# Item-sequence encoder: filter layers, tanh attention and a mixture of experts

A Trainium2 kernel in raw Bass, and a series of changes to it. Each change is traced through the code, then its result is given.

The kernel gathers item embeddings into `X`, runs two layers of a matmul filter and a feed-forward block, then an attention phase and a mixture of experts, each phase in its own set of SBUF and PSUM tensors. In the attention phase the vector, scalar and tensor engines each run their own `main(g)`, which walks two pairs `p` and eight heads `h`, with the step number `n = p * HEADS + h`. The last layer's feed-forward is, from group `AHEAD` on, threaded through the same loop, two groups ahead, in slots `k = b * HEADS + h`. The bank `PU` is reused in turn for the transposed input, the value products, the transposed output and one constant column. Semaphores that count up a fixed number of times per pair, step or group order the engines, and most of the SBUF buffers for a pair exist twice.

## The inputs

The reference program's inputs, by name, type and shape:

~~~text
x: int32 [64, 200]
L0_tok_item_emb: float32 [50001, 64]
L0_tok_pos_emb: float32 [200, 64]
L0_tok_ln0_w: float32 [64]
L0_tok_ln0_b: float32 [64]
L0_tok_cw: float32 [2, 101, 64, 2]
L0_tok_fln_w: float32 [2, 64]
L0_tok_fln_b: float32 [2, 64]
L0_tok_d1_w: float32 [2, 64, 256]
L0_tok_d1_b: float32 [2, 256]
L0_tok_d2_w: float32 [2, 256, 64]
L0_tok_d2_b: float32 [2, 64]
L0_tok_iln_w: float32 [2, 64]
L0_tok_iln_b: float32 [2, 64]
L0_attn_Wq: float32 [64, 512]
L0_attn_Wk: float32 [64, 512]
L0_attn_Wv: float32 [64, 512]
L0_attn_Wo: float32 [512, 64]
L0_ffn_Wr: float32 [64, 8]
L0_ffn_br: float32 [8]
L0_ffn_ln_g: float32 [8, 64]
L0_ffn_ln_b: float32 [8, 64]
L0_ffn_W1: float32 [8, 64, 256]
L0_ffn_b1: float32 [8, 256]
L0_ffn_W2: float32 [8, 256, 64]
L0_ffn_b2: float32 [8, 64]
~~~

## The kernel

This version passes the check below. Parts that the changes do not touch are left out, as marked.

~~~python
from contextlib import ExitStack
import concourse.bass as bass
from concourse import mybir
F32 = mybir.dt.float32
F16 = mybir.dt.float16
I32 = mybir.dt.int32
ALU = mybir.AluOpType
ACT = mybir.ActivationFunctionType
AX_X = mybir.AxisListType.X
RMAX = bass.bass_isa.ReduceOp.max
BATCH = 64
SEQ = 200
HID = 64
DFF = 256
HEADS = 8
EXPERTS = 8
EDIM = 256
LAYERS = 2
P = 128
S = SEQ // 2
TILES = 2 * BATCH
GT = 8
GROUPS = TILES // GT
NC = GT // 2 * S
PT_ = 4
PAIRS = BATCH // 2
AHEAD = 2
NBIN = SEQ // 2 + 1
LAGS = SEQ + S
CH = 4
CSTEPS = HID // CH
EPS_TOK = 1e-12
EPS_LN = 1e-5
# ... lines 34 to 39 left out
def first(g):
    return isinstance(g, int) and g == 0
# ... lines 42 to 62 left out
def build(nc, x, emb, pos, ln0_w, ln0_b, cw, fln_w, fln_b, d1_w, d1_b, d2_w, d2_b, iln_w, iln_b,
# ... lines 64 to 67 left out
    def sem(name):
        if name not in names:
            names[name] = ctx.enter_context(nc.semaphore(name))
        return names[name]
    def sb(stack, name, shape, dt=F32):
        return stack.enter_context(nc.sbuf_tensor(name, shape, dt))
    def pb(stack, name, shape, dt=F32):
        return stack.enter_context(nc.psum_tensor(name, shape, dt))
    zs = ExitStack()
    with ctx:
        X = sb(ctx, "X", [P, TILES, HID])
        EYE = sb(ctx, "EYE", [P, P])
        NHALF, PHALF = sb(ctx, "NHALF", [P, GT]), sb(ctx, "PHALF", [P, GT])
        EPS_T, EPS_L = sb(ctx, "EPS_T", [P, GT]), sb(ctx, "EPS_L", [P, GT])
# ... lines 82 to 85 left out
        BSUM = sb(ctx, "BSUM", [P, HID])
        FW = sb(ctx, "FW", [P, LAYERS])
        FB = sb(ctx, "FB", [P, LAYERS])
        LASTW = sb(ctx, "LASTW", [S, HID])
        LASTB = sb(ctx, "LASTB", [S, HID])
        CBIAS = sb(ctx, "CBIAS", [S, LAYERS, HID])
        AS = sb(ctx, "AS", [P, HEADS, HID], F16)
        BS = sb(ctx, "BS", [P, HEADS, HID], F16)
        W1S = sb(ctx, "W1S", [P, EXPERTS, EDIM], F16)
        WRS = sb(ctx, "WRS", [P, EXPERTS], F16)
# ... lines 96 to 98 left out
        BR = sb(ctx, "BR", [S, EXPERTS])
        SEL = sb(ctx, "SEL", [P, EXPERTS, HID], F16)
        IOTA = sb(ctx, "IOTA", [S, EXPERTS])
        MX = sb(ctx, "MX", [P, 4])
        SC = sb(ctx, "SC", [P, 4])
        with ExitStack() as st:
            IDX = sb(st, "IDX", [S, TILES], I32)
            POS = sb(st, "POS", [S, 2, HID])
            CWT = sb(st, "CWT", [NBIN, LAYERS, HID, 2])
            DRE = sb(st, "DRE", [NBIN, LAYERS, LAGS])
            DIM = sb(st, "DIM", [NBIN, LAYERS, LAGS])
            GAIN = sb(st, "GAIN", [HID, LAYERS])
            GB = sb(st, "GB", [S, LAYERS, HID])
            CW0 = sb(st, "CW0", [S, LAYERS, HID, 2])
            KERN = sb(st, "KERN", [HID, LAYERS, LAGS])
            WX = sb(st, "WX", [HID, 3, HEADS * HID])
            WXT = sb(st, "WXT", [HID, 3, HEADS, 2, HID])
            WO = sb(st, "WO", [HID, HEADS, HID])
            AN = sb(st, "AN", [P, HEADS, HID])
            BN = sb(st, "BN", [P, HEADS, HID])
            W1N = sb(st, "W1N", [P, EXPERTS, EDIM])
            W1R = sb(st, "W1R", [HID, EXPERTS, EDIM])
            LG = sb(st, "LG", [P, EXPERTS])
            LB = sb(st, "LB", [HID, EXPERTS])
            WRN = sb(st, "WRN", [P, EXPERTS])
            MXP = sb(st, "MXP", [P, 4])
            INV = sb(st, "INV", [P, 4])
            KP = pb(st, "KP", [HID, LAYERS, 512])
            TP = pb(st, "TP", [HID, 3, HEADS, HID])
            AP_ = pb(st, "AP_", [P, HEADS, HID])
            BP_ = pb(st, "BP_", [P, HEADS, HID])
            B1P = pb(st, "B1P", [P, EXPERTS, 2])
            LOADS = {}
            NEWTON = 15
            SUM, CEN, SQ = ([sb(st, f"n_{n}{i}", shape) for i in range(2)] for n, shape in
                            (("SUM", [S, GT]), ("CEN", [S, GT, HID]), ("SQ", [S, GT, HID])))
            SS, RS, RT = (sb(st, f"n_{n}", [S, GT]) for n in ("SS", "RS", "RT"))
# ... lines 136 to 192 left out
            @block.gpsimd
            def _(pool):
                pool.wait_ge(sem("ids_loaded"), 16)
                for t in range(TILES):
                    nc.gpsimd.indirect_dma_start(
                        X[0:S, t, :], None, emb, bass.IndirectOffsetOnAxis(ap=IDX[:, t:t + 1], axis=0)
                    ).then_inc(sem(f"gathered{t // GT}"), 16)
                    if t == 7 * GT:
                        pool.wait_ge(sem("maxima"), 4)
                        nc.gpsimd.partition_all_reduce(MX[:], MXP[:], P, RMAX).then_inc(sem("max_all"), 1)
                for g in range(GROUPS):
                    pool.wait_ge(sem(f"gathered{g}"), 16 * GT)
            @block.scalar
            def _(act):
                act.wait_ge(sem("wx_transposed"), 1)
                for i in range(3):
                    for d in range(2):
                        nc.scalar.copy(WXT[:, i, :, d, :], TP[:, i, :, :]).then_inc(sem("wxt_ready"), 1)
                for g in range(GROUPS):
                    act.wait_ge(sem("n_cen"), g + 1)
                    nc.scalar.activation(SQ[g % 2][:], CEN[g % 2][:], ACT.Square, scale=HID ** -0.5).then_inc(sem("n_sq"), 1)
# ... lines 214 to 283 left out
                def centre(g, b):
                    dve.wait_ge(sem(f"gathered{g}"), 16 * GT)
                    xg = X[0:S, g * GT:(g + 1) * GT, :]
                    xv = xg.rearrange("s (b u) h -> s b u h", u=2)
                    nc.vector.tensor_tensor(xv, xv, POS[:].unsqueeze(1).broadcast_to([S, GT // 2, 2, HID]),
                                            ALU.add).then_inc(sem("pos_added"), 1)
                    dve.wait_ge(sem("pos_added"), g + 1)
                    nc.vector.reduce_sum(SUM[b][:], xg, AX_X).then_inc(sem("n_sum"), 1)
                    dve.wait_ge(sem("n_sum"), g + 1)
                    nc.vector.scalar_tensor_tensor(CEN[b][:], SUM[b][:].unsqueeze(2).broadcast_to([S, GT, HID]),
                                                   -1.0 / HID, xg, ALU.mult, ALU.add).then_inc(sem("n_cen"), 1)
# ... lines 295 to 316 left out
        Z = sb(zs, "Z", [P, TILES, HID])
        for l in range(LAYERS):
            with ExitStack() as lay:
                with ExitStack() as st:
                    NT = 4
                    T = [sb(st, f"T{l}_{i}", [S, CH, SEQ]) for i in range(NT)]
                    YP = [pb(st, f"YP{l}_{i}", [S, CH, TILES]) for i in range(NT)]
# ... lines 324 to 326 left out
                    def _(sp):
                        def load(g, b):
                            need(sp, sem("conv_mm"), cb + g - NT + 1 if not isinstance(g, int) or g >= NT else 0)
                            src = bass.AP(tensor=kern_dram.tensor,
                                          offset=(l * HID + g * CH) * LAGS, ap=[[1, S], [LAGS, CH], [1, SEQ]])
                            sp.dma_start(T[b][:], src).then_inc(sem(f"filter_loaded{b}"), 16)
                        for g in range(CSTEPS):
                            load(g, g % NT)
# ... lines 335 to 351 left out
                    def _(dve):
                        def store(g, b):
                            dve.wait_ge(sem("conv_mm"), cb + g + 1)
                            nc.vector.tensor_tensor(
                                Z[0:S, :, g * CH:(g + 1) * CH].rearrange("s t c -> s c t"), YP[b][:],
                                CBIAS[:, l, g * CH:(g + 1) * CH].unsqueeze(2).broadcast_to([S, CH, TILES]),
                                ALU.add).then_inc(sem("conv_out"), 1)
                        for g in range(CSTEPS):
                            store(g, g % NT)
                with ExitStack() as st:
                    def two(name, shape, dt=F32):
                        return [sb(st, f"{name}{l}_{i}", shape, dt) for i in range(2)]
                    SUM, SS, RS = two("f_SUM", [S, 2, GT]), two("f_SS", [S, 2, GT]), two("f_RS", [S, 2, GT])
                    CEN, SQ = two("f_CEN", [S, 2, GT, HID]), two("f_SQ", [S, 2, GT, HID])
                    XN = two("f_XN", [S, GT, HID])
                    XT = two("f_XT", [P, NC])
                    G = two("f_G", [P, 2, 2, NC])
                    R = two("f_R", [P, NC])
                    HB = two("f_HB", [S, GT, HID])
                    PT = pb(st, f"f_PT{l}", [P, 512])
                    PH = [pb(st, f"f_PH{l}_{i}", [P, 512]) for i in range(4)]
                    PY = [pb(st, f"f_PY{l}_{i}", [P, 512]) for i in range(2)]
                    PR = pb(st, f"f_PR{l}", [S, GT, HID])
# ... lines 375 to 380 left out
                        def centre(k, src, g, b):
                            nc.vector.reduce_sum(SUM[b][:, k, :], src, AX_X).then_inc(sem(f"f_sum{k}"), 1)
                            dve.wait_ge(sem(f"f_sum{k}"), gb + g + 1)
                            nc.vector.scalar_tensor_tensor(
                                CEN[b][:, k], SUM[b][:, k, :].unsqueeze(2).broadcast_to([S, GT, HID]),
                                -1.0 / HID, src, ALU.mult, ALU.add).then_inc(sem(f"f_cen{k}"), 1)
                        def squares(k, g, b):
                            dve.wait_ge(sem(f"f_sq{k}"), gb + g + 1)
                            nc.vector.reduce_sum(SS[b][:, k, :], SQ[b][:, k], AX_X).then_inc(sem(f"f_ss{k}"), 1)
                        def scale(k, g, b, out_):
                            dve.wait_ge(sem(f"f_rs{k}"), gb + g + 1)
                            nc.vector.tensor_tensor(out_, CEN[b][:, k], RS[b][:, k, :].unsqueeze(2).broadcast_to([S, GT, HID]),
                                                    ALU.mult).then_inc(sem(f"f_norm{k}"), 1)
# ... lines 394 to 424 left out
                    def _(act):
                        def square(k, g, b):
                            act.wait_ge(sem(f"f_cen{k}"), gb + g + 1)
                            nc.scalar.activation(SQ[b][:, k], CEN[b][:, k], ACT.Square, scale=HID ** -0.5).then_inc(sem(f"f_sq{k}"), 1)
                        def affine(g, b):
                            act.wait_ge(sem("f_xt"), gb + g + 1)
                            if late(g):
                                act.wait_ge(sem("f_r"), gb + g - 1)
                            nc.scalar.activation(XT[b][:], PT[:, 0:NC], ACT.Identity, bias=FB[:, l:l + 1],
                                                 scale=FW[:, l:l + 1]).then_inc(sem("f_xt_sb"), 1)
# ... lines 435 to 444 left out
                    @block.gpsimd
                    def _(pool):
                        def rstd(k, g, b):
                            pool.wait_ge(sem(f"f_ss{k}"), gb + g + 1)
                            nc.gpsimd.tensor_tensor(RS[b][:, k, :], SS[b][:, k, :], EPS_T[0:S, :], ALU.add).then_inc(sem(f"f_var{k}"), 1)
                            pool.wait_ge(sem(f"f_var{k}"), gb + g + 1)
                            nc.gpsimd.tensor_tensor(RS[b][:, k, :], RS[b][:, k, :], NHALF[0:S, 0:GT],
                                                    ALU.pow).then_inc(sem(f"f_rs{k}"), 1)
                        pipelined(pool, count, 2, [(lambda g, b: rstd(0, g, b), 0), (lambda g, b: rstd(1, g, b), 2)])
# ... lines 454 to 480 left out
                        def transpose_out(g, b):
                            pe.wait_ge(sem("f_r"), gb + g + 1)
                            if not first(g):
                                pe.wait_ge(sem("f_cen1"), gb + g)
                            for p in range(GT // 2):
                                last = nc.tensor.transpose(PR[:, 2 * p:2 * p + 2, :], R[b][:, p * S:(p + 1) * S],
                                                           EYE[:])
                            last.then_inc(sem("f_rt"), 1)
                        pipelined(pe, count, 2, [(transpose_in, 1), (transpose_out, 2), (up, 1), (down, 1)])
        with ExitStack() as st:
            def two(name, shape, dt=F32):
                return [sb(st, f"{name}_{i}", shape, dt) for i in range(2)]
            SUM, SS, RS = two("a_SUM", [S, PT_]), two("a_SS", [S, PT_]), two("a_RS", [S, PT_])
            CEN, SQ, XN = two("a_CEN", [S, PT_, HID]), two("a_SQ", [S, PT_, HID]), two("a_XN", [S, PT_, 2, HID])
            H2, L2 = two("a_H2", [P, NC], F16), two("a_L2", [P, NC], F16)
            U = two("a_U", [S, PT_, HEADS, HID])
            TS = two("a_TS", [P, 2, NC], F16)
            AT = two("a_AT", [S, 2, NC])
            RO = two("a_RO", [P, SEQ])
            XS = two("a_XS", [P, 2])
            CB = two("a_CB", [P, 1])
            PU = pb(st, "a_PU", [P, 512])
            PT = PU
# ... lines 504 to 508 left out
            PF = pb(st, "x_PF", [P, 512])
            PFR = PF[0:S, :].rearrange("s (t h) -> s t h", h=HID)
            L1 = LAYERS - 1
            PTT = pb(st, "a_PTT", [P, 512])
            PO = pb(st, "a_PO", [P, 512])
            PS = [pb(st, f"a_PS{i}", [P, 2, 512]) for i in range(2)]
            block = st.enter_context(nc.Block())
            def exists(p):
                return not isinstance(p, int) or 0 <= p < PAIRS
            def tiles_of(p):
                return X[0:S, ds(p * PT_, PT_), :]
            def grouped(eng, begin, main):
                begin()
                main(0)
                with eng.Fori(1, GROUPS - AHEAD) as g:
                    main(g)
                for g in range(GROUPS - AHEAD, GROUPS):
                    main(g)
            def fed(g):
                return not isinstance(g, int) or g + AHEAD < GROUPS
            @block.vector
            def _(dve):
                def centre(p, b):
                    nc.vector.reduce_sum(SUM[b][:], tiles_of(p), AX_X).then_inc(sem("a_sum"), 1)
                    dve.wait_ge(sem("a_sum"), p + 1)
                    nc.vector.scalar_tensor_tensor(CEN[b][:], SUM[b][:].unsqueeze(2).broadcast_to([S, PT_, HID]),
                                                   -1.0 / HID, tiles_of(p), ALU.mult, ALU.add).then_inc(sem("a_cen"), 1)
                def squares(p, b):
                    dve.wait_ge(sem("a_sq"), p + 1)
                    nc.vector.reduce_sum(SS[b][:], SQ[b][:], AX_X).then_inc(sem("a_ss"), 1)
                def scale(p, b):
                    dve.wait_ge(sem("a_rs"), p + 1)
                    if late(p):
                        dve.wait_ge(sem("a_xt"), p - 1)
                    nc.vector.tensor_tensor(XN[b][:], CEN[b][:].unsqueeze(2).broadcast_to([S, PT_, 2, HID]),
                                            RS[b][:].unsqueeze(2).unsqueeze(3).broadcast_to([S, PT_, 2, HID]),
                                            ALU.mult).then_inc(sem("a_norm"), 1)
                def low(p, b):
                    dve.wait_ge(sem("a_h2"), 2 * p + 2)
                    nc.vector.tensor_tensor(L2[b][:], PT[:, 0:NC], H2[b][:], ALU.subtract).then_inc(sem("a_l2"), 1)
                def values(p, b, i):
                    dve.wait_ge(sem("a_u"), p * PT_ + i + 1)
                    nc.vector.tensor_copy(U[b][:, i, :, :].rearrange("s h d -> s (h d)"),
                                          PU[0:S, :]).then_inc(sem("a_u_sb"), 1)
                def query_low(n, h):
                    own, other = slice((h % 2) * HID, (h % 2 + 1) * HID), slice((1 - h % 2) * HID, (2 - h % 2) * HID)
                    ts = TS[h // 2 % 2]
                    dve.wait_ge(sem("a_tcast"), n + 1)
                    nc.vector.tensor_tensor(ts[other, h % 2, :], PTT[own, 0:NC], ts[own, h % 2, :],
                                            ALU.subtract).then_inc(sem("a_tlow"), 1)
                def feed_forward(g, k):
                    v = nc.vector
                    zg = Z[0:S, ds((g + AHEAD) * GT, GT), :]
                    xg = X[0:S, ds((g + AHEAD) * GT, GT), :]
                    def wide(t):
                        return t.unsqueeze(2).broadcast_to([S, GT, HID])
                    if k in (0, 10):
                        i = k // 10
# ... lines 567 to 577 left out
                    if k in (3, 13):
                        i = k // 10
                        dve.wait_ge(sem(f"x_rs{i}"), g + 1)
                        v.tensor_tensor((fXN, fHB)[i][:], fCEN[:, i], wide(fRS[:, i, :]), ALU.mult).then_inc(sem(f"x_norm{i}"), 1)
                    if k == 9:
                        dve.wait_ge(sem("x_y"), g + 1)
                        v.scalar_tensor_tensor(fR[:], PF[:, 0:NC], D2B[:, L1:L1 + 1], fXT[:], ALU.add,
                                               ALU.add).then_inc(sem("x_r"), 1)
                    if k == 14:
                        dve.wait_ge(sem("x_norm1"), g + 1)
                        v.tensor_tensor(fHB[:], fHB[:], LASTW[:].unsqueeze(1).broadcast_to([S, GT, HID]),
                                        ALU.mult).then_inc(sem("x_w"), 1)
                    if k == 15:
                        dve.wait_ge(sem("x_w"), g + 1)
                        v.tensor_tensor(xg, fHB[:], LASTB[:].unsqueeze(1).broadcast_to([S, GT, HID]),
                                        ALU.add).then_inc(sem("x_b"), 1)
                def constant(p, b):
                    dve.wait_ge(sem("a_c"), p + 1)
                    nc.vector.tensor_scalar(CB[b][:], PU[:, 2 * P:2 * P + 1], SC[:, 1:2], None, ALU.mult).then_inc(sem("a_cb"), 1)
                def add(p):
                    dve.wait_ge(sem("a_ot"), p + 1)
                    xv = tiles_of(p).rearrange("s (b u) d -> s u b d", u=2)
                    nc.vector.tensor_tensor(xv, xv, PU[0:S, 0:2 * P].rearrange("s (u b d) -> s u b d", u=2, b=2),
                                            ALU.add).then_inc(sem("a_added"), 1)
                def begin():
                    centre(0, 0)
                    squares(0, 0)
                    scale(0, 0)
                    low(0, 0)
                    for i in range(PT_):
                        values(0, 0, i)
                    query_low(0, 0)
                    query_low(1, 1)
                def main(g):
                    for b in range(2):
                        p = 2 * g + b
                        nxt, nb = p + 1, 1 - b
                        for h in range(HEADS):
                            n = p * HEADS + h
                            if h < HEADS - 2 or exists(nxt):
                                query_low(n + 2, (h + 2) % HEADS)
                            if h == 2:
                                constant(p, b)
                            if h == 2 and exists(p - 1):
                                add(p - 1)
                            if exists(nxt):
                                if h == 0:
                                    if b and not first(g):
                                        dve.wait_ge(sem("x_b"), g)
                                    centre(nxt, nb)
                                if h == 1:
                                    squares(nxt, nb)
                                if h == 2:
                                    scale(nxt, nb)
                                if h == 4:
                                    low(nxt, nb)
                                if h >= 4:
                                    values(nxt, nb, h - 4)
                            if fed(g):
                                feed_forward(g, b * HEADS + h)
                grouped(dve, begin, main)
                add(PAIRS - 1)
            @block.gpsimd
            def _(pool):
                def rstd(p, b):
                    pool.wait_ge(sem("a_ss"), p + 1)
                    nc.gpsimd.tensor_tensor(RS[b][:], SS[b][:], EPS_L[0:S, 0:PT_], ALU.add).then_inc(sem("a_var"), 1)
                    pool.wait_ge(sem("a_var"), p + 1)
                    nc.gpsimd.tensor_tensor(RS[b][:], RS[b][:], NHALF[0:S, 0:PT_], ALU.pow).then_inc(sem("a_rs"), 1)
                def feed_forward(g, i):
                    pool.wait_ge(sem(f"x_ss{i}"), g + 1)
                    nc.gpsimd.tensor_tensor(fRS[:, i, :], fSS[:, i, :], EPS_T[0:S, :], ALU.add).then_inc(sem(f"x_var{i}"), 1)
                    pool.wait_ge(sem(f"x_var{i}"), g + 1)
                    nc.gpsimd.tensor_tensor(fRS[:, i, :], fRS[:, i, :], NHALF[0:S, :], ALU.pow).then_inc(sem(f"x_rs{i}"), 1)
                def main(g):
                    for b in range(2):
                        if exists(2 * g + b + 1):
                            rstd(2 * g + b + 1, 1 - b)
                        if fed(g):
                            feed_forward(g, b)
                grouped(pool, lambda: rstd(0, 0), main)
            @block.scalar
            def _(act):
                def square(p, b):
                    act.wait_ge(sem("a_cen"), p + 1)
                    nc.scalar.activation(SQ[b][:], CEN[b][:], ACT.Square, scale=HID ** -0.5).then_inc(sem("a_sq"), 1)
                def high(p, b):
                    act.wait_ge(sem("a_xt"), p + 1)
                    for bb in range(2):
                        cols = slice(bb * SEQ, (bb + 1) * SEQ)
                        nc.scalar.activation(H2[b][:, cols], PT[:, cols], ACT.Identity,
                                             accum_out=XS[b][:, bb:bb + 1]).then_inc(sem("a_h2"), 1)
                def query_high(pair, h):
# ... lines 671 to 673 left out
                def feed_forward(g, k):
                    if k in (0, 10):
                        i = k // 10
                        act.wait_ge(sem(f"x_cen{i}"), g + 1)
                        nc.scalar.activation(fSQ[:, i], fCEN[:, i], ACT.Square, scale=HID ** -0.5).then_inc(sem(f"x_sq{i}"), 1)
                    if k == 4:
                        act.wait_ge(sem("x_xt"), g + 1)
                        nc.scalar.activation(fXT[:], PF[:, 0:NC], ACT.Identity, bias=FB[:, L1:L1 + 1],
                                             scale=FW[:, L1:L1 + 1]).then_inc(sem("x_xt_sb"), 1)
                    if 5 <= k <= 8:
                        i = k - 5
                        act.wait_ge(sem("x_h"), 4 * g + i + 1)
                        nc.scalar.activation(fG[:, i, :], PF[:, 0:NC], ACT.Gelu,
                                             bias=D1B[:, L1, i % 2:i % 2 + 1]).then_inc(sem("x_g"), 1)
                def tanh(n, k):
# ... lines 689 to 691 left out
                    nc.scalar.activation(AT[k][:], PS[k][0:S, :, 0:NC], ACT.Tanh,
                                         scale=SC[0:S, 0:1]).then_inc(sem("a_tanh"), 1)
                def relu(p, b):
                    act.wait_ge(sem("a_av"), (p + 1) * HEADS)
                    if late(p):
                        act.wait_ge(sem("a_ot"), p - 1)
                    act.wait_ge(sem("a_cb"), p + 1)
                    nc.scalar.activation(RO[b][:], PO[:, 0:SEQ], ACT.Relu, bias=CB[b][:], scale=SC[:, 1:2]).then_inc(sem("a_relu"), 1)
                def begin():
                    square(0, 0)
# ... lines 702 to 704 left out
                def main(g):
                    for b in range(2):
                        p = 2 * g + b
                        nxt, nb = p + 1, 1 - b
                        for h in range(HEADS):
                            n = p * HEADS + h
                            k = b * HEADS + h
                            if h < HEADS - 2 or exists(nxt):
                                query_high(p * (HEADS // 2) + h // 2 + 1, (h + 2) % HEADS)
                            if h == 4 and exists(nxt):
                                high(nxt, nb)
                            if fed(g) and 4 <= k <= 8:
                                feed_forward(g, k)
                            tanh(n, h % 2)
                            if h == 0 and exists(p - 1):
                                relu(p - 1, nb)
                            if h == 0 and exists(nxt):
                                square(nxt, nb)
                            if fed(g) and k in (0, 10):
                                feed_forward(g, k)
                grouped(act, begin, main)
                relu(PAIRS - 1, (PAIRS - 1) % 2)
            @block.tensor
            def _(pe):
                def transpose_in(p, b):
                    pe.wait_ge(sem("a_norm"), p + 1)
                    if not first(p):
                        pe.wait_ge(sem("a_u_sb"), p * PT_)
                    for i in range(PT_):
                        last = nc.tensor.transpose(PT[:, i * S:(i + 1) * S],
                                                   XN[b][:, i, :, :], EYE[0:S, 0:S])
                    last.then_inc(sem("a_xt"), 1)
                def values(p, b, i):
                    pe.wait_ge(sem("a_l2"), p + 1)
                    if not (isinstance(p, int) and p == 0 and i == 0):
                        pe.wait_ge(sem("a_u_sb"), p * PT_ + i)
                    cols = slice(i * S, (i + 1) * S)
                    nc.tensor.matmul(PU[0:S, :], H2[b][:, cols], BS[:], start=True, stop=False)
                    nc.tensor.matmul(PU[0:S, :], L2[b][:, cols], BS[:], start=False, stop=True).then_inc(sem("a_u"), 1)
                def query(pair, b, h):
                    if not first(pair):
# ... lines 746 to 749 left out
                def feed_forward(g, k):
# ... lines 751 to 760 left out
                            pe.wait_ge(sem("x_xt_sb"), g + 1)
                        else:
                            pe.wait_ge(sem("x_g"), 4 * g + i)
                        nc.tensor.matmul(PF[:, 0:NC], D1Z[:, L1, i // 2, i % 2 * P:(i % 2 + 1) * P], fXT[:],
                                         start=True, stop=True).then_inc(sem("x_h"), 1)
                    if k == 8:
                        pe.wait_ge(sem("x_g"), 4 * g + 4)
                        for c in range(2):
                            for par in range(2):
                                last = nc.tensor.matmul(PF[par * HID:(par + 1) * HID, 0:NC], D2[:, L1, c, :],
                                                        fG[:, 2 * par + c, :], start=(c == 0), stop=(c == 1))
                        last.then_inc(sem("x_y"), 1)
                    if k == 9:
                        pe.wait_ge(sem("x_r"), g + 1)
                        for p in range(GT // 2):
                            last = nc.tensor.transpose(PFR[:, 2 * p:2 * p + 2, :], fR[:, p * S:(p + 1) * S], EYE[:])
                        last.then_inc(sem("x_rt"), 1)
                def scores(n, b, h):
                    pe.wait_ge(sem("a_tlow"), n + 1)
                    if late(n):
                        pe.wait_ge(sem("a_tanh"), n - 1)
                    for bb in range(2):
                        for jc in range(2):
                            cols = slice((2 * bb + jc) * S, (2 * bb + jc + 1) * S)
                            o = PS[h % 2][0:S, bb, jc * SEQ:(jc + 1) * SEQ]
                            q = TS[h // 2 % 2][:, h % 2, bb * SEQ:(bb + 1) * SEQ]
                            nc.tensor.matmul(o, H2[b][:, cols], q, start=True, stop=False)
                            last = nc.tensor.matmul(o, L2[b][:, cols], q, start=False, stop=True)
                    last.then_inc(sem("a_s"), 1)
                def constant(p, b):
                    if first(p):
                        pe.wait_ge(sem("a_u_sb"), PT_)
                    for bb in range(2):
                        last = nc.tensor.matmul(PU[bb * HID:(bb + 1) * HID, 2 * P:2 * P + 1], BSUM[:], XS[b][:, bb:bb + 1],
                                                start=True, stop=True)
                    last.then_inc(sem("a_c"), 1)
                def mix(n, b, h):
                    pe.wait_ge(sem("a_tanh"), n + 1)
                    for jc in range(2):
                        for bb in range(2):
                            last = nc.tensor.matmul(PO[bb * HID:(bb + 1) * HID, 0:SEQ], U[b][:, 2 * bb + jc, h, :],
                                                    AT[h % 2][:, bb, jc * SEQ:(jc + 1) * SEQ],
                                                    start=(h == 0 and jc == 0), stop=(h == HEADS - 1 and jc == 1))
                    last.then_inc(sem("a_av"), 1)
                def transpose_out(p, b):
                    pe.wait_ge(sem("a_relu"), p + 1)
                    for u in range(2):
                        last = nc.tensor.transpose(PU[0:S, u * P:(u + 1) * P], RO[b][:, u * S:(u + 1) * S], EYE[:])
                    last.then_inc(sem("a_ot"), 1)
                def begin():
                    transpose_in(0, 0)
                    for i in range(PT_):
                        values(0, 0, i)
                    query(0, 0, 0)
                def main(g):
                    for b in range(2):
                        p = 2 * g + b
                        nxt, nb = p + 1, 1 - b
                        for h in range(HEADS):
                            n = p * HEADS + h
                            if h % 2 == 0:
                                pair = p * (HEADS // 2) + h // 2 + 1
                                if h < HEADS - 2:
                                    query(pair, b, h + 2)
                                elif exists(nxt):
                                    query(pair, nb, 0)
                            scores(n, b, h)
                            if h > 0:
                                if h == 1 and exists(p - 1):
                                    pe.wait_ge(sem("a_relu"), p)
                                if h == 1:
                                    pe.wait_ge(sem("a_u_sb"), (p + 1) * PT_)
                                mix(n - 1, b, h - 1)
                            elif exists(p - 1):
                                mix(n - 1, nb, HEADS - 1)
                            if h == 1 and exists(p - 1):
                                transpose_out(p - 1, nb)
                            if h == 1:
                                constant(p, b)
                            if exists(nxt):
                                if h == 3:
                                    pe.wait_ge(sem("a_cb"), p + 1)
                                    if exists(p - 1):
                                        pe.wait_ge(sem("a_added"), p)
                                    transpose_in(nxt, nb)
                                if h >= 4:
                                    values(nxt, nb, h - 4)
                            if fed(g):
                                feed_forward(g, b * HEADS + h)
                grouped(pe, begin, main)
# ... lines 851 to 853 left out
        with ExitStack() as st:
            def two(name, shape, dt=F32):
                return [sb(st, f"{name}_{i}", shape, dt) for i in range(2)]
            SUM, SS, RS, RV, VR = (two(f"m_{n}", [S, GT]) for n in ("SUM", "SS", "RS", "RV", "VR"))
            CEN, SQ, XN = two("m_CEN", [S, GT, HID]), two("m_SQ", [S, GT, HID]), two("m_XN", [S, GT, 2, HID])
# ... lines 859 to 862 left out
            ETILE = sb(st, "m_E", [S, GT])
            WG = sb(st, "m_WG", [S, GT, EXPERTS])
            WP = sb(st, "m_WP", [S, GT, P], F16)
            EYE16 = sb(st, "m_EYE16", [S, S], F16)
            WT = two("m_WT", [P, 2, NC], F16)
            G = two("m_G", [P, 2, 2, NC])
            WBS = two("m_WBS", [P, NC])
            YW = two("m_YW", [P, NC])
            ACC = two("m_ACC", [P, NC])
            ZERO = sb(st, "m_ZERO", [P, NC])
            OUT = two("m_OUT", [S, GT, HID])
            PT = [pb(st, f"m_PT{i}", [P, 512]) for i in range(2)]
            PL = PT[0]
            PH = [pb(st, f"m_PH{i}", [P, 512]) for i in range(4)]
            PY = pb(st, "m_PY", [P, 512])
            PW = pb(st, "m_PW", [P, 512])
            PW16 = PT[1][:, 0:NC].bitcast(F16)
            out_v = out.rearrange("b (u s) h -> s (b u) h", u=2)
            block = st.enter_context(nc.Block())
            def exists(g):
                return not isinstance(g, int) or 0 <= g < GROUPS
            @block.sync
            def _(sp):
                for g in range(GROUPS):
                    sp.wait_ge(sem("m_out"), g + 1)
                    sp.dma_start(out_v[:, g * GT:(g + 1) * GT, :], OUT[g % 2][:]).then_inc(sem(f"m_stored{g % 2}"), 16)
                for b in range(2):
                    sp.wait_ge(sem(f"m_stored{b}"), 16 * (GROUPS // 2))
            NR = 20
            @block.vector
            def _(dve):
# ... lines 894 to 898 left out
                def tiles_of(g):
                    return X[0:S, ds(g * GT, GT), :]
                def centre(g, b):
                    nc.vector.reduce_sum(SUM[b][:], tiles_of(g), AX_X).then_inc(sem("m_sum"), 1)
                    dve.wait_ge(sem("m_sum"), g + 1)
                    nc.vector.scalar_tensor_tensor(CEN[b][:], SUM[b][:].unsqueeze(2).broadcast_to([S, GT, HID]),
                                                   -1.0 / HID, tiles_of(g), ALU.mult, ALU.add).then_inc(sem("m_cen"), 1)
                def squares(g, b):
                    dve.wait_ge(sem("m_sq"), g + 1)
                    nc.vector.reduce_sum(SS[b][:], SQ[b][:], AX_X).then_inc(sem("m_ss"), 1)
                def scale(g, b):
                    dve.wait_ge(sem("m_rs"), g + 1)
                    nc.vector.tensor_tensor(XN[b][:], CEN[b][:].unsqueeze(2).broadcast_to([S, GT, 2, HID]),
                                            RS[b][:].unsqueeze(2).unsqueeze(3).broadcast_to([S, GT, 2, HID]),
                                            ALU.mult).then_inc(sem("m_norm"), 1)
                def low(g, b):
                    for i in range(2):
                        dve.wait_ge(sem("m_h2"), 2 * g + i + 1)
                        nc.vector.tensor_tensor(L2[b][:, i, :], PT[i][:, 0:NC], H2[b][:, i, :],
                                                ALU.subtract).then_inc(sem("m_l2"), 1)
                def route(g, b, part):
# ... lines 920 to 924 left out
                    def bc(t):
                        return t[:].unsqueeze(2).broadcast_to([S, GT, EXPERTS])
                    iota = IOTA[:].unsqueeze(1).broadcast_to([S, GT, EXPERTS])
                    v = nc.vector
# ... lines 929 to 1013 left out
            @block.gpsimd
            def _(pool):
                pool.wait_ge(sem("m_init"), 4)
                def rstd(g, b):
                    step = [3 * g]
                    def link(ins):
                        ins.then_inc(sem("m_stat"), 1)
                        step[0] = step[0] + 1
                        pool.wait_ge(sem("m_stat"), step[0])
                    q = nc.gpsimd
                    pool.wait_ge(sem("m_ss"), g + 1)
                    link(q.tensor_tensor(RV[b][:], SS[b][:], EPS_L[0:S, :], ALU.add))
                    link(q.tensor_tensor(VR[b][:], RV[b][:], EPS_L[0:S, :], ALU.mult))
                    link(q.tensor_tensor(VR[b][:], VR[b][:], SS[b][:], ALU.add))
                    q.tensor_tensor(RS[b][:], VR[b][:], NHALF[0:S, 0:GT], ALU.pow).then_inc(sem("m_rs"), 1)
                def logit_scale(g, b):
                    step = [3 * g]
                    def link(ins):
                        ins.then_inc(sem("m_stat2"), 1)
                        step[0] = step[0] + 1
                        pool.wait_ge(sem("m_stat2"), step[0])
                    q = nc.gpsimd
                    pool.wait_ge(sem("m_rs"), g + 1)
                    link(q.tensor_tensor(RV[b][:], RV[b][:], NHALF[0:S, 0:GT], ALU.pow))
                    link(q.tensor_tensor(RV[b][:], RV[b][:], VR[b][:], ALU.mult))
                    link(q.tensor_tensor(RV[b][:], RV[b][:], RS[b][:], ALU.mult))
                    q.tensor_tensor(RV[b][:], RV[b][:], SC[0:S, 3:4].broadcast_to([S, GT]), ALU.mult).then_inc(sem("m_rv"), 1)
                def exponent(g, b):
                    pool.wait_ge(sem("m_diff"), g + 1)
                    nc.gpsimd.tensor_tensor(EX[:], ETILE[:], DF[:], ALU.pow).then_inc(sem("m_exp"), 1)
                def accumulate(n, e, b):
                    pool.wait_ge(sem("m_yw"), n + 1)
                    if e == 0:
                        nc.gpsimd.tensor_tensor(ACC[b][:], YW[0][:], ZERO[:], ALU.add).then_inc(sem("m_acc"), 1)
                    else:
                        pool.wait_ge(sem("m_acc"), n)
                        nc.gpsimd.tensor_tensor(ACC[b][:], ACC[b][:], YW[e % 2][:], ALU.add).then_inc(sem("m_acc"), 1)
                def begin(g, b):
                    if first(g):
# ... lines 1053 to 1055 left out
                def main(g, b):
                    nxt, nb = g + 1, 1 - b
                    for e in range(EXPERTS):
                        n = g * EXPERTS + e
                        if exists(nxt):
                            if e == 2:
                                rstd(nxt, nb)
                            if e == 3:
                                logit_scale(nxt, nb)
                            if e == 7:
                                exponent(nxt, nb)
                        if e > 0:
                            accumulate(n - 1, e - 1, b)
                        elif exists(g - 1):
                            accumulate(n - 1, EXPERTS - 1, nb)
# ... lines 1071 to 1073 left out
            def _(act):
# ... lines 1075 to 1084 left out
                def gelu(n, e):
                    if late(n):
                        act.wait_ge(sem("m_y"), n - 1)
                    for i in range(4):
                        k, c = divmod(i, 2)
                        act.wait_ge(sem("m_h"), 4 * n + i + 1)
                        nc.scalar.activation(G[e % 2][:, k, c, :], PH[i][:, 0:NC], ACT.Gelu, bias=B1S[:, e, c:c + 1],
                                             scale=SC[:, 2:3]).then_inc(sem("m_gelu"), 1)
                def begin(g, b):
                    if first(g):
# ... lines 1095 to 1097 left out
                def main(g, b):
                    nxt, nb = g + 1, 1 - b
                    for e in range(EXPERTS):
                        gelu(g * EXPERTS + e, e)
                        if exists(nxt):
                            if e == 0:
                                square(nxt, nb)
                            if e == 4:
                                high(nxt, nb)
                        if e == 0 and not first(g):
                            weights(g, b)
# ... lines 1109 to 1158 left out
                def transpose_out(g, b):
                    pe.wait_ge(sem("m_acc"), EXPERTS * (g + 1))
                    for p in range(GT // 2):
                        last = nc.tensor.transpose(PT[0][0:S, p * P:(p + 1) * P], ACC[b][:, p * S:(p + 1) * S], EYE[:])
                    last.then_inc(sem("m_ot"), 1)
# ... lines 1164 to 1191 left out
_INS = ["x", "L0_tok_item_emb", "L0_tok_pos_emb", "L0_tok_ln0_w", "L0_tok_ln0_b", "L0_tok_cw", "L0_tok_fln_w",
# ... lines 1193 to 1195 left out
def kernel(**inputs):
# ... lines 1197 to 1218 left out
    for name in _INS + list(consts):
        a = _np.ascontiguousarray(inputs[name] if name in inputs else consts[name])
        arrays[f"in_{name}_dram"] = a
        args.append(nc.dram_tensor(f"in_{name}_dram", a.shape, _mybir.dt.from_np(a.dtype), kind="ExternalInput").ap())
    args.append(nc.dram_tensor("kernels_dram", (LAYERS, HID, LAGS), F32, kind="Internal").ap())
    args.append(nc.dram_tensor("out_0_dram", (BATCH, SEQ, HID), F32, kind="ExternalOutput").ap())
# ... lines 1225 to 1228 left out
~~~

## The check

Each version is built for the chip and then run in the instruction-level simulator with its race detector on. The run must end, and the outputs must be finite and agree with the reference within bounds. A version can fail by a data race (a PSUM bank conflict among them), a semaphore race, a deadlock, NaN or inf, wrong values, a read of memory that it has not written, or a refusal by the build. The simulator fills memory that was never written with NaN and refuses most reads of bytes that still belong to an earlier tile.

## Change 1, to the kernel above

~~~diff
--- before.py
+++ after.py
@@ -829,7 +829,7 @@
                                 if h == 1 and exists(p - 1):
                                     pe.wait_ge(sem("a_relu"), p)
                                 if h == 1:
-                                    pe.wait_ge(sem("a_u_sb"), (p + 1) * PT_)
+                                    constant(p, b)
                                 mix(n - 1, b, h - 1)
                             elif exists(p - 1):
                                 mix(n - 1, nb, HEADS - 1)
~~~

On the tensor queue, the wait on `a_u_sb` ahead of a pair's first `mix` becomes a call of `constant(p, b)`, and the later call at `h == 1` stays. Two things are to be checked: whether the pair's `values` copies have left `PU` and filled `U[b]` before `constant` writes and `mix` reads, and whether `a_c` at `p + 1` still means pair `p`'s column is written.

`constant` on the tensor queue waits for `a_u_sb` only under `if first(p):`, so pair 0 waits for 4 copies and pair 1 for none. The queue's `values(1, 1, 3)` waited for `p * PT_ + i` = 7. After it come `a_tlow` at 9 and 10 and `a_relu` at 1. Vector issues `query_low(9, 1)`, which brings `a_tlow` to 10, ahead of its eighth copy at `h == 7`; `a_relu` at 1 rests on `a_cb` at 1 from pair 0's `h == 2`.

So that copy can still be reading `PU` when the inserted `constant(1, 1)` writes column 256. `PU` is one bank, and the Trainium skill's page "PSUM — Partial Sum Buffer" rules out two engines in one bank and quadrant, even at different bytes. This is a data race.

Two calls raise `a_c` by 2 per pair. It stands at 2 after pair 0, so vector's pair-1 wait for 2 no longer means pair 1. That wait comes later in any case: vector's `constant(1, 1)` is queued behind the copy already in conflict.

Verdict: it fails with a data race.

Result: the version failed with a data race.

~~~text
PsumBankConflict: PSUM bank conflict (core 0): PE WRITE(a_PU) and the earlier DVE READ(a_PU) both use PSUM bank 0, partitions 0-31, and nothing orders them: the earlier instruction is DVE instruction #577 and engine PE is only synchronized with DVE instructions through #576. Two engines may not access one 2048-byte PSUM bank within the same 32-partition quadrant at the same time, reads included and whether or not their bytes overlap (here partitions 0-99 on DVE and 0-63 on PE): the bank is one single-ported RAM per partition and the hardware does not arbitrate. On trn2 the NEFF runs to completion and NRT reports TRAINIUM_NC_ERROR_TYPE_PSUM_COLLISION (NRT_EXEC_COMPLETED_WITH_ERR, code 1004), a colliding read can return corrupted data and a colliding Activation or DVE write is mostly dropped; measured for every pairing of a PE write, an Activation read or write and a DVE read or write in one block, clean across quadrants and across banks. Order the two with a semaphore wait, or put them on different banks. (neuron-cc's scheduler fences such pairs, in a pass concourse does not run; Tile serializes the accesses to each PSUM bank.)
[cut]
~~~

## Change 2, to the kernel above

~~~diff
--- before.py
+++ after.py
@@ -614,23 +614,23 @@
                         nxt, nb = p + 1, 1 - b
                         for h in range(HEADS):
                             n = p * HEADS + h
+                            if h == 4 and exists(nxt):
+                                low(nxt, nb)
                             if h < HEADS - 2 or exists(nxt):
                                 query_low(n + 2, (h + 2) % HEADS)
-                            if h == 2:
+                            if h == 3:
                                 constant(p, b)
-                            if h == 2 and exists(p - 1):
+                            if h == 3 and exists(p - 1):
                                 add(p - 1)
                             if exists(nxt):
                                 if h == 0:
                                     if b and not first(g):
                                         dve.wait_ge(sem("x_b"), g)
                                     centre(nxt, nb)
-                                if h == 1:
+                                if h == 2:
                                     squares(nxt, nb)
-                                if h == 2:
+                                if h == 3:
                                     scale(nxt, nb)
-                                if h == 4:
-                                    low(nxt, nb)
                                 if h >= 4:
                                     values(nxt, nb, h - 4)
                             if fed(g):
~~~

On the vector queue, `low` moves ahead of `query_low` at `h == 4`, `squares` moves to `h == 2`, and `constant`, `add` and `scale` move to `h == 3`. Two things are to be checked: whether `low` can get its `a_h2` without the `query_low` now behind it, and whether `transpose_in` at `h == 3` gets `a_cb`, `a_added` and `a_norm` without a circular wait.

`low(nxt, nb)` waits for `a_h2` from scalar's `high`, which waits for `a_xt` from `transpose_in` at the tensor queue's `h == 3`. Ahead of `high`, scalar runs `query_high` for head 6, whose query opens the tensor queue's `h == 4`. The `scores` at `h == 3` and `h == 4` need `a_tlow` at 8p + 4 and 8p + 5, raised at vector's `h == 1` and `h == 2`. The `query_low` now behind `low` raises `a_tlow` to 8p + 7, which `scores` wants at `h == 6`. `low` gets its counts without it.

At vector's `h == 3`, `constant` waits for `a_c` and `add` for `a_ot`, both raised at the tensor queue's `h == 1`. `scale` waits for `a_rs`: gpsimd's `rstd` follows `squares` at `h == 2`, which follows scalar's `square` and vector's `centre` at `h == 0`. The leading `query_low` takes head 5, queried at `h == 2`. All of these come before `transpose_in`, so no circle forms, and `a_cb` and `a_added` still end vector's reads of `PU` before it writes.

Verdict: it passes the check.

Result: the version passed the check.

## Change 3, to the kernel above

~~~diff
--- before.py
+++ after.py
@@ -770,7 +770,7 @@
                                 last = nc.tensor.matmul(PF[par * HID:(par + 1) * HID, 0:NC], D2[:, L1, c, :],
                                                         fG[:, 2 * par + c, :], start=(c == 0), stop=(c == 1))
                         last.then_inc(sem("x_y"), 1)
-                    if k == 9:
+                    if k == 11:
                         pe.wait_ge(sem("x_r"), g + 1)
                         for p in range(GT // 2):
                             last = nc.tensor.transpose(PFR[:, 2 * p:2 * p + 2, :], fR[:, p * S:(p + 1) * S], EYE[:])
@@ -833,9 +833,9 @@
                                 mix(n - 1, b, h - 1)
                             elif exists(p - 1):
                                 mix(n - 1, nb, HEADS - 1)
-                            if h == 1 and exists(p - 1):
+                            if h == 2 and exists(p - 1):
                                 transpose_out(p - 1, nb)
-                            if h == 1:
+                            if h == 2:
                                 constant(p, b)
                             if exists(nxt):
                                 if h == 3:
~~~

On the tensor queue, the transposes of `fR` move from `k == 9` to `k == 11`, and `transpose_out` and `constant` move from `h == 1` to `h == 2`. Two things are to be checked: whether the queues that need `x_rt` can wait until `k == 11` without blocking what the tensor queue needs to get there, and whether `PU` is free for each writer from `transpose_out` to `transpose_in`.

Slot `k == 11` ends the odd pair's `h == 3`. Vector's second normalisation opens in its branch `if k in (0, 10)`, at the end of `h == 2`, and scalar's slot 10 waits there for `x_cen1`. Suppose both stop at that point. The tensor queue's `h == 3` needs `a_tlow` at 8p + 4, raised at vector's `h == 1`; `a_cb`, `a_added` and `a_norm`, raised at vector's `h == 2` ahead of its slot 10; and `a_tanh` at 8p + 3, which scalar's `tanh` raises ahead of its own slot 10. `x_r` was raised at slot 9. The queue reaches `k == 11` and releases both.

The wait for `a_u_sb` at `(p + 1) * PT_` stays at `h == 1`, so vector's copies have left `PU` before `transpose_out` writes at `h == 2`. `constant` follows it, and the Trainium skill's page "TensorE: Matmul & The Clock Gate" has matmuls complete in program order, so `a_c` covers both before vector's `constant` and `add` read. Vector's `h == 2` waits for them, while the tensor queue's `scores` and `mix` at `h == 2` need `a_tlow` at 8p + 3 from vector's `h == 0` and `a_tanh` at 8p + 2 from scalar's `h == 1`, so that wait ends too. `transpose_in` waits for `a_cb` and `a_added`, so `PU` is free again.

Verdict: it passes the check.

Result: the version passed the check.
